# Cross-attention with relative positions followed by a top-1 mixture of experts

A Trainium2 kernel in raw Bass, and a series of changes to it. Each change is traced through the code, then its result is given.

The kernel handles 64 batches as G = 4 groups of 16, and `schedule()` builds one list of items that the engines' loops walk, each issuing its own share of an item. For each group the inputs are loaded in two halves of 512 tokens, `x` is normalised, both are transposed and projected, and the queries and keys are split into bf16 parts and stacked into `q_st` and `k_st`. For a `scores` item PE adds content, position and mask matmuls into one PSUM bank of `score`, and DVE then reduces that bank into `colmax`. The items `rows`, `shift` and `pv` carry the softmax and the product with the values, and the later items do the projection, the second norm, the gate and the experts' two layers. Named semaphores in `S` order the engines, and PSUM banks 6 and 7 are handed between producer and reader by `full` and `free`.

## The inputs

The reference program's inputs, by name, type and shape:

~~~text
x: float32 [64, 64, 128]
ctx_1024: float32 [64, 64, 128]
mask_1xSxS2_bf1: bool [1, 64, 64]
L0_xattn_w_q: float32 [128, 128]
L0_xattn_w_k: float32 [128, 128]
L0_xattn_w_v: float32 [128, 128]
L0_xattn_w_p: float32 [128, 128]
L0_xattn_w_o: float32 [128, 128]
L0_xattn_b_u: float32 [16, 8]
L0_xattn_b_v: float32 [16, 8]
L0_ffn_Wg: float32 [128, 8]
L0_ffn_bg: float32 [8]
L0_ffn_W1: float32 [8, 128, 128]
L0_ffn_b1: float32 [8, 128]
L0_ffn_W2: float32 [8, 128, 128]
L0_ffn_b2: float32 [8, 128]
~~~

## The kernel

This version passes the check below. Parts that the changes do not touch are left out, as marked.

~~~python
from contextlib import ExitStack
import concourse.bass as bass
from concourse import mybir
F32 = mybir.dt.float32
BF16 = mybir.dt.bfloat16
U8 = mybir.dt.uint8
ALU = mybir.AluOpType
ACT = mybir.ActivationFunctionType
AX = mybir.AxisListType.X
B, T, D = 64, 64, 128
H, DK = 16, 8
HP = H // 2
E = 8
GB = 16
G = B // GB
GT = GB * T
HT = GT // 2
TT = HT // 128
NT = GT // 128
IH = 16
NM = H // 4
NQ = G * NM
NU = 2 * NQ
EPS = 1e-5
SCALE = float(DK) ** -0.5
NEG = 1e30
Q_PART = (0, 0, 0, 1, 1, 2)
K_PART = (0, 1, 2, 0, 1, 0)
NS = len(Q_PART)
RUNS_K = ((0, 3, 0, 1), (3, 2, 0, 1), (5, 1, 0, 1))
RUNS_Q = ((0, 3, 0, 0), (3, 2, 1, 0), (5, 1, 2, 0))
KC = NS * 2 * DK
KB = KC + 6
VW = DK + 1
def schedule():
    GAP = (0, None)
    def front(k):
        items = []
        for hf in range(2):
            items += [(0, ("load", k, hf)), (0, ("ln1", k, hf)), (9, ("cT", k, hf)), GAP, (9, ("xT", k, hf)),
                      (9, ("k", k, hf)), GAP, (9, ("q", k, hf)), (14, ("v", k, hf)), GAP]
        return items + [(0, ("stack", k))]
    def post(k):
        items = [(0, ("norm", k, hf)) for hf in range(2)] + [GAP]
        for hf in range(2):
            items += [(0, ("load_x1", k, hf)), (9, ("aT", k, hf)), GAP, (14, ("proj", k, hf)), (0, ("ln2", k, hf)),
                      GAP, GAP, (9, ("x2T", k, hf)), GAP, (5, ("gate", k, hf)), GAP, (5, ("ohT", k, hf)), GAP]
            items += [(3, ("sel", k, hf, e)) for e in range(3)]
            items += [(0, ("pick", k, hf, "up", e)) for e in range(2)] + [GAP]
            for e in range(E):
                if e + 3 < E:
                    items.append((3, ("sel", k, hf, e + 3)))
                if e + 2 < E:
                    items.append((0, ("pick", k, hf, "up", e + 2)))
                items.append((9, ("up", k, hf, e)))
            items.append((2, ("gelu", k, hf)))
            items += [(0, ("pick", k, hf, "down", e)) for e in range(2)] + [GAP]
            for e in range(E):
                if e + 2 < E:
                    items.append((0, ("pick", k, hf, "down", e + 2)))
                items.append((9, ("down", k, hf, e)))
            items += [(2, ("y", k, hf)), GAP, (9, ("out", k, hf))]
        return items
    def fill(out, items, share):
        cost = 0
        while items and cost < share:
            c, item = items.pop(0)
            if item is None:
                break
            out.append(item)
            cost += c
    def worth(items):
        return sum(c for c, _ in items)
    out = []
    for _, item in front(0):
        if item == ("xT", 0, 0):
            out.append(("setup", 0))
        if item == ("v", 0, 0):
            out.append(("zeros", 0))
        if item is not None:
            out.append(item)
    for g in range(G + 1):
        ahead = front(g + 1) if g + 1 < G else []
        behind = post(g - 1) if g else []
        if g == G:
            out += [("shift", NU - 1), ("pv", NQ - 1)] + [item for _, item in behind if item]
            break
        slots = 4 * NM
        for s in range(slots):
            u, half = 2 * NM * g + s // 2, s % 2
            out.append(("scores", u, half))
            if half == 0 and u % 2 and u >= 3:
                out.append(("pv", (u - 3) // 2))
            if half == 1 and u:
                out.append(("shift", u - 1))
            fill(out, ahead, worth(ahead) / max(slots * 3 // 4 - s, 1))
            if s >= 2:
                fill(out, behind, worth(behind) / (slots - s))
            if half == 1:
                out.append(("rows", u))
        out += [item for _, item in ahead + behind if item]
    return out
MISC = ("xT", "cT", "q", "k", "v", "aT", "proj", "x2T", "gate", "ohT", "sel", "out")
def xattn_moe_kernel(nc, x, ctx_in, mask, w_q, w_k, w_v, w_p, w_o, b_u, b_v, Wg, bg, W1, b1, W2, b2,
                     c_ident, c_pe, c_small, c_shift, c_perm, c_ones, out):
    steps = schedule()
    turn = {item: n for n, item in enumerate(i for i in steps if i[0] in MISC)}
    x_t = x.rearrange("(k b) t d -> k (b t) d", b=GB).rearrange("k (c n p) d -> (k c) p n d", c=2, p=128)
    c_t = ctx_in.rearrange("(k b) t d -> k (b t) d", b=GB).rearrange("k (c n p) d -> (k c) p n d", c=2, p=128)
    o_t = out.rearrange("(k b) t d -> k (b t) d", b=GB).rearrange("k (c n p) d -> (k c) p n d", c=2, p=128)
    q_dram = nc.dram_tensor("q_parts", (G, 3, D, GT), BF16, kind="Internal").ap()
    k_dram = nc.dram_tensor("k_parts", (G, 3, D, GT), BF16, kind="Internal").ap()
    p_dram = nc.dram_tensor("p_parts", (3, D, 128), BF16, kind="Internal").ap()
    c_dram = nc.dram_tensor("c_parts", (3, H, 128), BF16, kind="Internal").ap()
    ctx = ExitStack()
    with ctx:
        def sb(name, shape, dt=F32):
            return ctx.enter_context(nc.sbuf_tensor(name, shape, dt))
        def sem(name):
            return ctx.enter_context(nc.semaphore(name))
# ... lines 121 to 189 left out
        xn2 = sb("xn2", [128, TT, D])
        x2T = sb("x2T", [128, HT])
        logit = sb("logit", [128, TT, E])
        top = sb("top", [128, TT])
        first = sb("first", [128, TT])
        is_top = sb("is_top", [128, TT, E])
        key = sb("key", [128, TT, E])
        onehot = sb("onehot", [128, TT, 3, E])
        ohT = sb("ohT", [3 * E, HT], BF16)
        chosen = sb("chosen", [128, E, HT], BF16)
        hid = sb("hid", [128, HT])
        yT = sb("yT", [128, HT])
        ps = ctx.enter_context(nc.psum_tensor("ps", [128, 8, 512], F32))
        score = [[ps[:, 2 * p + ih, :] for ih in range(2)] for p in range(2)]
        row_ps = ps[:, 4, 0:64]
        pv_ps = ps[:, 4, 64:64 + NT * 4 * VW]
        ffn_ps = ps[:, 5, :]
        misc = [ps[:, 6, :], ps[:, 7, :]]
        names = """mhalf first_consts late_consts w_perm b_ps b_perm ones consts zeroed val_zeroed prep bias_heads rev ph_rev ph_cst rev_split cst_split bias_split p_out c_out pos_in bias_in
            x_in c_in stats mv vare rstd xn xT cT cT_used qf qh r1q qm ql kf kh r1k km kl q_out k_out q_in0 q_in1 q_in2 k_in0 k_in1 k_in2 v_in
            scored colmaxed rows rowmaxed rowmax_h shift_v shift_x shifted prob pv att
            rden attn_n aT x_res x1 stats2 mv2 vare2 rstd2 xn2 x2T logit top is_top key first onehot ohT
            chosen picked_v picked_p up down hid yT y_out stored0 stored1 full0 full1 free0 free1 ffn_full ffn_free proj_done
            xT_used q_done k_done gated hid_used yT_used aT_used""".split()
        S = {n: sem("s_" + n) for n in names}
        full = [S["full0"], S["full1"]]
        free = [S["free0"], S["free1"]]
        q_in = [S[f"q_in{i}"] for i in range(3)]
        k_in = [S[f"k_in{i}"] for i in range(3)]
        stored = [S["stored0"], S["stored1"]]
        N_CONST = 11
        def fill_wait(eng, item):
            n = turn[item] if isinstance(item, tuple) else item
            if n >= 2:
                eng.wait_ge(free[n % 2], n // 2)
            return misc[n % 2], full[n % 2]
        def read_wait(eng, item):
            n = turn[item] if isinstance(item, tuple) else item
            eng.wait_ge(full[n % 2], n // 2 + 1)
            return misc[n % 2], free[n % 2]
        def pick(eng, done, what, c, e, n):
            eng.wait_ge(S["chosen"], E * c + e + 1)
            if what == "up":
                eng.wait_ge(S["x2T"], c + 1)
                src = x2T
            else:
                eng.wait_ge(S["hid"], c + 1)
                src = hid
            if n >= 2:
                m = n - 2
                half, kind, i = m // E, (m // (E // 2)) % 2, m % (E // 2)
                eng.wait_ge(S[("up", "down")[kind]], E * half + 2 * i + e % 2 + 1)
            eng.tensor_tensor(picked[:, 2 * (e % 2) + n % 2, :], src[:], chosen[:, e, :], ALU.mult).then_inc(done, 1)
        block = ctx.enter_context(nc.Block())
        @block.sync
        def _(sp):
            for dst, src in ((ident[:], c_ident), (wq_in, w_q), (wk_in, w_k), (wv[:], w_v)):
                sp.dma_start(dst, src).then_inc(S["first_consts"], 16)
            sp.dma_start(x_in[:], x_t[0]).then_inc(S["x_in"], 16)
            sp.dma_start(c_in[:], c_t[0]).then_inc(S["c_in"], 16)
            for dst, src in ((small[:], c_small), (perm, c_perm),
# ... lines 251 to 254 left out
                             (b12[:, 0, :], b1), (b12[:, 1, :], b2)):
                sp.dma_start(dst, src).then_inc(S["consts"], 16)
            for i in range(3):
                sp.dma_start(q_st[i][KC:KB, :, :, :], c_ones.bitcast(BF16)).then_inc(S["ones"], 16)
            for item in steps:
                what, k = item[0], item[1]
                if what == "load":
                    c = 2 * k + item[2]
                    if c:
                        sp.wait_ge(S["xn"], c * TT)
                        sp.dma_start(x_in[:], x_t[c]).then_inc(S["x_in"], 16)
                        sp.wait_ge(S["cT"], c)
                        sp.dma_start(c_in[:], c_t[c]).then_inc(S["c_in"], 16)
                    if c == 1:
                        sp.wait_ge(S["rev_split"], 4)
                        sp.dma_start(p_dram.rearrange("s p t -> p s t"), rev_part[:]).then_inc(S["p_out"], 16)
                        sp.wait_ge(S["cst_split"], 4)
                        sp.dma_start(c_dram.rearrange("s h t -> h s t"), cst_part[:]).then_inc(S["c_out"], 16)
                        sp.wait_ge(S["bias_split"], 4)
                        for s in range(3):
                            sp.dma_start(b12_rows[s * E:(s + 1) * E, :, :], b12_part[:, :, s, :])\
                              .then_inc(S["bias_in"], 16)
                        sp.wait_ge(S["p_out"], 16)
                        for h2 in range(2):
                            for s, n_slot, part, step in RUNS_K:
                                r = (h2 * NS + s) * DK
                                for mh in range(2):
                                    src = p_dram[part:part + n_slot, 64 * mh + 32 * h2:64 * mh + 32 * h2 + 32]
                                    sp.dma_start(pos[r:r + n_slot * DK, 4 * mh:4 * mh + 4, :],
                                                 src.rearrange("s (d q) t -> s d q t", q=4))\
                                      .then_inc(S["pos_in"], 16)
                        sp.wait_ge(S["c_out"], 16)
                        sp.dma_start(pos[KC:KB, :, :], c_dram.rearrange("s (h2 q) t -> (s h2) q t", h2=2))\
                          .then_inc(S["pos_in"], 16)
                elif what == "stack":
                    sp.wait_ge(S["qh"], 2 * k + 2)
# ... lines 291 to 299 left out
                    if k == 0:
                        sp.wait_ge(S["zeroed"], 3)
                    for m in range(2):
                        n = 2 * k + m
                        if n >= 3:
                            sp.wait_ge(S["scored"], 2 * NM * (n - 2))
                        for h2 in range(2):
                            rows = slice(64 * m + 32 * h2, 64 * m + 32 * h2 + 32)
# ... lines 308 to 336 left out
            def inverse_root(c, stat, variance, scaled, root, suffix):
                pool.wait_ge(S["mv" + suffix], TT * (c + 1))
                if c:
                    pool.wait_ge(S["rstd" + suffix], c)
                    pool.wait_ge(S["xn" + suffix], TT * c)
                pool.tensor_scalar(scaled[:], variance, EPS, None, ALU.add).then_inc(S["vare" + suffix], 1)
                pool.wait_ge(S["vare" + suffix], c + 1)
                if c == 0:
                    pool.wait_ge(S["mhalf"], 1)
                pool.tensor_tensor(root[:], scaled[:], mhalf[:], ALU.pow).then_inc(S["rstd" + suffix], 1)
# ... lines 347 to 378 left out
        def _(act):
            for item in steps:
# ... lines 381 to 413 left out
                elif what in ("q", "k"):
# ... lines 415 to 422 left out
                    if k and hf == 0:
                        act.wait_ge(S[what + "_out"], 16 * k)
                    act.activation(part[:, 0, cols], bank, func, **args).then_inc(S[what + "h"], 1)
                    act.wait_ge(S[what + "h"], c + 1)
                    act.sem_inc(done, 1)
                elif what == "v" :
                    bank, done = read_wait(act, item)
                    if k >= 2:
                        act.wait_ge(S["pv"], NM * (k - 1))
                    if c == 0:
                        act.wait_ge(S["val_zeroed"], 6)
                    for bp in range(2):
                        for hpar in range(2):
# ... lines 436 to 443 left out
                elif what == "aT":
                    bank, done = read_wait(act, item)
                    if c:
                        act.wait_ge(S["proj_done"], c)
                    act.activation(aT[:], bank, ACT.Copy).then_inc(S["aT"], 1)
                    act.wait_ge(S["aT"], c + 1)
                    act.sem_inc(done, 1)
                elif what == "x2T":
                    bank, done = read_wait(act, item)
                    if c:
                        act.wait_ge(S["gated"], c)
                        act.wait_ge(S["picked_v"], E * (c - 1) + E // 2)
                        act.wait_ge(S["picked_p"], E * (c - 1) + E // 2)
                    act.activation(x2T[:], bank, ACT.Copy).then_inc(S["x2T"], 1)
                    act.wait_ge(S["x2T"], c + 1)
                    act.sem_inc(done, 1)
                elif what == "ohT":
                    bank, done = read_wait(act, item)
                    if c:
                        act.wait_ge(S["ffn_full"], 2 * c)
                    act.activation(ohT[:], bank[0:3 * E, :], ACT.Copy).then_inc(S["ohT"], 1)
                    act.wait_ge(S["ohT"], c + 1)
                    act.sem_inc(done, 1)
                elif what == "sel":
                    e = item[3]
                    bank, done = read_wait(act, item)
                    if c:
                        act.wait_ge(S["picked_p" if e % 2 else "picked_v"], E * (c - 1) + E // 2 + e // 2 + 1)
                    act.activation(chosen[:, e, :], bank, ACT.Copy).then_inc(S["chosen"], 1)
                    act.wait_ge(S["chosen"], E * c + e + 1)
# ... lines 474 to 486 left out
        def _(dve):
            dve.wait_ge(S["first_consts"], 16 * 4)
            def permute(dst, src):
                for hpar in range(2):
                    for mh in range(2):
                        o = dst[:, 64 * mh:64 * mh + 64].rearrange("k (r hpar ml) -> k hpar ml r", hpar=2, ml=2)
                        i = src[:, 64 * hpar + 32 * mh:64 * hpar + 32 * mh + 32].rearrange("k (ml r) -> k ml r", ml=2)
                        dve.tensor_copy(o[:, hpar, :, :], i).then_inc(S["w_perm"], 1)
            permute(wq, wq_in)
            permute(wk, wk_in)
            def setup():
                dve.wait_ge(S["consts"], 16 * N_CONST)
                permute(wp, wp_in)
                dve.wait_ge(S["b_ps"], 1)
                dve.tensor_copy(b_perm[:], score[0][0][:, 0:2]).then_inc(S["b_perm"], 1)
                dve.tensor_copy(ident_h[:], ident[:]).then_inc(S["prep"], 1)
                dve.tensor_copy(shift_sel[:], shift_f).then_inc(S["prep"], 1)
                dve.tensor_copy(mask_f[:], mask_u[:]).then_inc(S["prep"], 1)
                dve.wait_ge(S["b_perm"], 1)
                dve.tensor_tensor(bias_diff[:], b_perm[:, 1:2], b_perm[:, 0:1], ALU.subtract).then_inc(S["prep"], 1)
                dve.wait_ge(S["prep"], 4)
                dve.tensor_scalar(bias_heads[:], head_of, bias_diff[:, 0:1], None, ALU.mult)\
                   .then_inc(S["bias_heads"], 1)
                for h2 in range(2):
                    dve.tensor_scalar(mask_neg[:, h2, :], mask_f[0:64, :], 1.0, NEG, ALU.subtract, ALU.mult)\
                       .then_inc(S["prep"], 1)
                dve.tensor_reduce(any_key[:, 0:1], mask_f[:], AX, ALU.max).then_inc(S["prep"], 1)
                dve.wait_ge(S["prep"], 7)
                dve.reciprocal(any_key[:, 1:2], any_key[:, 0:1]).then_inc(S["prep"], 1)
                dve.wait_ge(S["prep"], 8)
                dve.tensor_tensor(any_key[:, 2:3], any_key[:, 0:1], any_key[:, 1:2], ALU.mult).then_inc(S["prep"], 1)
                dve.wait_ge(S["ph_rev"], 1)
                dve.tensor_copy(rev[:, 0, :], score[0][1][:, 0:128]).then_inc(S["rev"], 1)
                dve.wait_ge(S["rev"], 1)
                split(rev[:, 0, :], rev[:, 1, :], [rev_part[:, s, :] for s in range(3)], S["rev_split"], 0)
                dve.wait_ge(S["ph_cst"], 1)
                dve.tensor_copy(cst[:, 0, :], score[1][0][0:H, 0:128]).then_inc(S["rev"], 1)
                dve.wait_ge(S["rev"], 2)
                split(cst[:, 0, :], cst[:, 1, :], [cst_part[:, s, :] for s in range(3)], S["cst_split"], 0)
                split(b12[:], b12_rest[:], [b12_part[:, :, s, :] for s in range(3)], S["bias_split"], 0)
            def zeros():
                for i in range(3):
                    dve.memset(q_st[i][0:KC, :, :, :], 0.0).then_inc(S["zeroed"], 1)
                    if i < 2:
                        dve.memset(val[i][:], 0.0).then_inc(S["val_zeroed"], 1)
                        dve.wait_ge(S["val_zeroed"], 3 * i + 1)
                        for hpar in range(2):
                            dve.memset(val[i][64 * hpar:64 * hpar + 64, :, :, hpar * VW + DK], 1.0)\
                               .then_inc(S["val_zeroed"], 1)
            def split(whole, rest, parts, done, n):
                dve.tensor_copy(parts[0], whole).then_inc(done, 1)
                dve.wait_ge(done, n + 1)
                dve.tensor_tensor(rest, whole, parts[0], ALU.subtract).then_inc(done, 1)
                dve.wait_ge(done, n + 2)
                dve.tensor_copy(parts[1], rest).then_inc(done, 1)
                dve.wait_ge(done, n + 3)
                dve.tensor_tensor(parts[2], rest, parts[1], ALU.subtract).then_inc(done, 1)
            def norm_stats(c, tiles, stat, agg, suffix):
                if c:
                    dve.wait_ge(S["xn" + suffix], TT * c)
                    dve.wait_ge(S["rstd" + suffix], c)
                for t in range(TT):
                    dve.bn_stats(stat[:, t, :], tiles(t)).then_inc(S["stats" + suffix], 1)
                for t in range(TT):
                    dve.wait_ge(S["stats" + suffix], TT * c + t + 1)
                    dve.bn_aggr(agg[:, t, :], stat[:, t, :]).then_inc(S["mv" + suffix], 1)
            def norm_apply(c, tiles, agg, root, dst, suffix):
                dve.wait_ge(S["rstd" + suffix], c + 1)
                dve.wait_ge(S["mv" + suffix], TT * (c + 1))
                for t in range(TT):
                    dve.tensor_scalar(dst[:, t, :], tiles(t), agg[:, t, 0:1], root[:, t:t + 1],
                                      ALU.subtract, ALU.mult).then_inc(S["xn" + suffix], 1)
            for item in steps:
                what, k = item[0], item[1]
                if what == "setup":
                    setup()
                    continue
                if what == "zeros":
                    zeros()
                    continue
                if what == "scores":
                    u = k
                    if u >= 2:
                        dve.wait_ge(S["rows"], u - 1)
                    for ih in (item[2],):
                        dve.wait_ge(S["scored"], 2 * u + ih + 1)
                        dve.tensor_reduce(colmax[:, u % 2, ih * 16:(ih + 1) * 16],
                                          score[u % 2][ih].rearrange("p (b i) -> p b i", i=32), AX, ALU.max,
                                          apply_transpose=True).then_inc(S["colmaxed"], 1)
                    continue
                if what == "rows":
                    u = k
                    dve.wait_ge(S["rows"], u + 1)
                    if u:
                        dve.wait_ge(S["shift_v"], u)
                    dve.tensor_reduce(rowmax[:], row_ps.rearrange("p (jh i) -> p i jh", jh=2), AX, ALU.max)\
                       .then_inc(S["rowmaxed"], 1)
                    dve.wait_ge(S["rowmaxed"], u + 1)
                    dve.tensor_copy(rowmax_h[:], rowmax[:]).then_inc(S["rowmax_h"], 1)
                    dve.wait_ge(S["rowmax_h"], u + 1)
# ... lines 587 to 602 left out
                elif what in ("q", "k"):
# ... lines 604 to 606 left out
                    if c:
                        dve.wait_ge(S[what + "l"], c)
                    dve.tensor_tensor(rest[:], full_f[:], part[:, 0, cols], ALU.subtract).then_inc(S["r1" + what], 1)
                    dve.wait_ge(S["r1" + what], c + 1)
                    if k and hf == 0:
                        dve.wait_ge(S[what + "_out"], 16 * k)
                    dve.tensor_copy(part[:, 1, cols], rest[:]).then_inc(S[what + "m"], 1)
                elif what == "norm":
                    dve.wait_ge(S["att"], NM * (k + 1))
                    sums = att[:, hf * TT:(hf + 1) * TT, :, :].rearrange("p n h (hpar v) -> p (n h hpar) v", hpar=2)
                    if c:
# ... lines 618 to 638 left out
                elif what == "ln2":
                    norm_stats(c, lambda t: x1[:, hf, t, :], stats2, mv2, "2")
                    if c:
                        dve.wait_ge(S["x2T"], c)
                    norm_apply(c, lambda t: x1[:, hf, t, :], mv2, rstd2, xn2, "2")
                elif what == "gate":
# ... lines 645 to 647 left out
                    else:
                        dve.wait_ge(S["late_consts"], 16 * 5)
                    dve.tensor_tensor(logit[:], bank[:, 0:TT * E].rearrange("p (n e) -> p n e", e=E),
                                      bg_row[:].unsqueeze(1).broadcast_to([128, TT, E]), ALU.add)\
# ... lines 652 to 664 left out
                    if c:
                        dve.wait_ge(S["ohT"], c)
                    for s in range(3):
                        last = dve.tensor_tensor(onehot[:, :, s, :], key[:],
# ... lines 669 to 680 left out
        def _(pe):
            def setup():
                pe.wait_ge(S["consts"], 16 * N_CONST)
                pe.matmul(score[0][0][:, 0:2], perm, b_uv[:], start=True, stop=True).then_inc(S["b_ps"], 1)
                pe.wait_ge(S["w_perm"], 12)
                pe.matmul(score[0][1][:, 0:128], wp, pe_rev, start=True, stop=True).then_inc(S["ph_rev"], 1)
                pe.wait_ge(S["bias_heads"], 1)
                pe.wait_ge(S["rev"], 1)
                pe.matmul(score[1][0][0:H, 0:128], bias_heads[:], rev[:, 0, :], start=True, stop=True)\
                  .then_inc(S["ph_cst"], 1)
            def transposes(item, tiles, rows=128):
                bank, done = fill_wait(pe, item)
                for t in range(TT):
                    last = pe.transpose(bank[0:rows, t * 128:(t + 1) * 128], tiles(t), ident[:])
                return last, done
# ... lines 696 to 700 left out
                if v:
                    pe.wait_ge(S["att"], v)
                for b in range(GB):
                    r = 64 * (b % 2)
                    for h2 in range(2):
                        at = ((b // 2) * 2 + h2) * 2 * VW
                        last = pe.matmul(pv_ps[r:r + 64, at:at + 2 * VW], prob[:, v % 2, h2 * GB + b, :],
                                         val[g % 2][:, b, 2 * m + h2, :], start=True, stop=True)
                last.then_inc(S["pv"], 1)
            for item in steps:
                what, k = item[0], item[1]
                if what == "setup":
                    setup()
                elif what == "scores":
                    u = k
                    v, ih = divmod(u, 2)
                    n, ml = divmod(v, NM // 2)
                    m = v % NM
                    if ih == 0 and ml == 0 and item[2] == 0:
                        pe.wait_ge(q_in[n % 3], 16 * 6 * (n // 3 + 1))
                        pe.wait_ge(k_in[n % 3], 16 * 6 * (n // 3 + 1))
                    if u == 0 and item[2] == 0:
                        pe.wait_ge(S["prep"], 7)
                        pe.wait_ge(S["rev"], 2)
                        pe.wait_ge(S["pos_in"], 16 * 13)
                        pe.wait_ge(S["ones"], 16 * 3)
                    if u >= 2:
                        pe.wait_ge(S["prob"], 2 * (u - 2) + item[2] + 1)
                    qs, ks = q_st[n % 3], k_st[n % 3]
                    for iq in (item[2],):
                        bank = score[u % 2][iq]
                        i0 = (2 * ih + iq) * IH
                        rows = [bank[64 * hpar:64 * hpar + 64, :].rearrange("p (h2 b i) -> p h2 b i", h2=2, b=GB)
                                for hpar in range(2)]
                        query = [qs[:, 2 * hpar + ml, :, :].rearrange("p h2 (b t) -> p h2 b t", b=GB)
                                 for hpar in range(2)]
                        for b in range(GB):
                            for hpar in range(2):
                                pe.matmul(rows[hpar][:, :, b, :], ks[0:KC, 2 * hpar + ml, b * T:(b + 1) * T],
                                          query[hpar][0:KC, :, b, i0:i0 + IH], start=(b == 0), stop=False,
                                          skip_group_check=True)
                        for i in range(IH):
                            t = T - 1 - i0 - i
                            for hpar in range(2):
                                pe.matmul(rows[hpar][:, :, :, i], pos[0:KB, 4 * (m // 2) + 2 * hpar + ml, t:t + T],
                                          query[hpar][0:KB, :, :, i0 + i], start=False, stop=False,
                                          skip_group_check=True)
                        pe.matmul(bank, mask_neg[:].rearrange("p a j -> p (a j)"),
                                  ident_h[0:64, i0:i0 + IH].unsqueeze(1).broadcast_to([64, 2 * GB, IH]),
                                  start=False, stop=True, skip_group_check=True).then_inc(S["scored"], 1)
                elif what == "rows":
                    u = k
                    pe.wait_ge(S["colmaxed"], 2 * (u + 1))
                    if u >= 3:
                        pe.wait_ge(S["att"], (u - 1) // 2)
                    for h2 in range(2):
                        r = slice(64 * h2, 64 * h2 + 64)
                        for part in range(2):
                            o = slice(64 * h2 + 32 * part, 64 * h2 + 32 * part + 32)
                            last = pe.matmul(row_ps[o, :], colmax[r, u % 2, :], ident[r, r], start=True, stop=True)
                    last.then_inc(S["rows"], 1)
                elif what == "pv":
                    pv(k)
                elif what == "shift":
                    u = k
                    pe.wait_ge(S["shift_x"], 2 * (u + 1))
                    for ih in range(2):
                        last = pe.matmul(score[u % 2][ih], shift_sel[:], shift_x[:, u % 2, ih, :, :], start=False,
# ... lines 769 to 772 left out
                else:
                    hf = item[2]
                    c = 2 * k + hf
                    if what == "xT":
                        pe.wait_ge(S["xn"], TT * (c + 1))
                        if c == 0:
                            pe.wait_ge(S["first_consts"], 16 * 4)
                        last, done = transposes(item, lambda t: xn[:, t, :])
                        last.then_inc(done, 1)
# ... lines 782 to 787 left out
                    elif what == "q":
                        bank, done = fill_wait(pe, item)
                        pe.wait_ge(S["xT"], c + 1)
                        if c == 0:
                            pe.wait_ge(S["w_perm"], 8)
                        pe.matmul(bank, wq[:], xT[:], start=True, stop=True).then_inc(done, 1)
                        pe.wait_ge(done, turn[item] // 2 + 1)
                        pe.sem_inc(S["q_done"], 1)
                    elif what == "k":
                        bank, done = fill_wait(pe, item)
                        pe.wait_ge(S["cT"], c + 1)
                        pe.matmul(bank, wk[:], cT[:], start=True, stop=True).then_inc(done, 1)
                    elif what == "v":
                        bank, done = fill_wait(pe, item)
# ... lines 802 to 813 left out
                    elif what == "proj":
                        bank, done = fill_wait(pe, item)
                        pe.wait_ge(S["aT"], c + 1)
                        if c == 0:
                            pe.wait_ge(S["late_consts"], 16 * 5)
                        for t in range(TT):
                            last = pe.matmul(bank[:, t * 128:(t + 1) * 128], aT[:, t * 128:(t + 1) * 128], wo[:],
# ... lines 821 to 828 left out
                    elif what == "gate":
                        bank, done = fill_wait(pe, item)
                        pe.wait_ge(S["x2T"], c + 1)
                        for t in range(TT):
                            last = pe.matmul(bank[:, t * E:(t + 1) * E], x2T[:, t * 128:(t + 1) * 128], wg[:],
# ... lines 834 to 841 left out
                    elif what == "sel":
                        e = item[3]
                        bank, done = fill_wait(pe, item)
                        pe.wait_ge(S["ohT"], c + 1)
                        pe.matmul(bank, ident_h[0:E, e:e + 1].broadcast_to([E, 128]), ohT[0:E, :], start=True, stop=True).then_inc(done, 1)
                    elif what in ("up", "down"):
                        e = item[3]
                        n = (E // 2) * (2 * c + (what == "down")) + e // 2
                        pe.wait_ge(S["picked_p" if e % 2 else "picked_v"], n + 1)
                        if e == 0:
                            if what == "down":
# ... lines 853 to 891 left out
_INS = ["x", "ctx_1024", "mask_1xSxS2_bf1", "L0_xattn_w_q", "L0_xattn_w_k", "L0_xattn_w_v", "L0_xattn_w_p",
        "L0_xattn_w_o", "L0_xattn_b_u", "L0_xattn_b_v", "L0_ffn_Wg", "L0_ffn_bg", "L0_ffn_W1", "L0_ffn_b1",
        "L0_ffn_W2", "L0_ffn_b2"]
def kernel(**inputs):
# ... lines 896 to 901 left out
    def give(name, a):
        arrays[name] = a
        args.append(nc.dram_tensor(name, a.shape, _mybir.dt.from_np(a.dtype), kind="ExternalInput").ap())
# ... lines 905 to 909 left out
    args.append(nc.dram_tensor("out_0_dram", (B, T, D), _mybir.dt.float32, kind="ExternalOutput").ap())
# ... lines 911 to 914 left out
~~~

## The check

Each version is built for the chip and then run in the instruction-level simulator with its race detector on. The run must end, and the outputs must be finite and agree with the reference within bounds. A version can fail by a data race (a PSUM bank conflict among them), a semaphore race, a deadlock, NaN or inf, wrong values, a read of memory that it has not written, or a refusal by the build. The simulator fills memory that was never written with NaN and refuses most reads of bytes that still belong to an earlier tile.

## Change 1, to the kernel above

~~~diff
--- before.py
+++ after.py
@@ -734,14 +734,14 @@
                                 for hpar in range(2)]
                         query = [qs[:, 2 * hpar + ml, :, :].rearrange("p h2 (b t) -> p h2 b t", b=GB)
                                  for hpar in range(2)]
-                        for b in range(GB):
-                            for hpar in range(2):
-                                pe.matmul(rows[hpar][:, :, b, :], ks[0:KC, 2 * hpar + ml, b * T:(b + 1) * T],
-                                          query[hpar][0:KC, :, b, i0:i0 + IH], start=(b == 0), stop=False,
+                        for hpar in range(2):
+                            for b in range(GB):
+                                pe.matmul(rows[hpar][:, :, b, :], ks[0:KB, 2 * hpar + ml, b * T:(b + 1) * T],
+                                          query[hpar][0:KB, :, b, i0:i0 + IH], start=(b == 0), stop=False,
                                           skip_group_check=True)
-                        for i in range(IH):
-                            t = T - 1 - i0 - i
-                            for hpar in range(2):
+                        for hpar in range(2):
+                            for i in range(IH):
+                                t = T - 1 - i0 - i
                                 pe.matmul(rows[hpar][:, :, :, i], pos[0:KB, 4 * (m // 2) + 2 * hpar + ml, t:t + T],
                                           query[hpar][0:KB, :, :, i0 + i], start=False, stop=False,
                                           skip_group_check=True)
~~~

The change makes `hpar` the outer loop of the content and position matmuls in `scores`, and widens the content contraction from rows `0:KC` to `0:KB` of `ks` and `query`. Two things are to be checked: whether rows `KC:KB` of every `k_st` hold zeros when the content matmuls read them, and whether each `start=(b == 0)` matmul clears only its own `hpar` half of `bank`.

KC is 6 * 2 * 8 = 96 and KB is 102, so `ks[0:KB, ...]` takes in rows 96 to 101. At u = 0 the `scores` branch waits for `q_in[0]`, which counts the queries, for `k_in[0]` at 16 * 6, and for `prep`, `rev`, `pos_in` and `ones`. Six transfers are the three runs of `RUNS_K` for two `h2`; their 3 + 2 + 1 slots of 8 rows, twice, make 96 rows. The 13 of `pos_in` fill `pos`, the three of `ones` fill `q_st[i][KC:KB]`, and the seven of `prep` and two of `rev` are DVE constants.

`zeros` raises `zeroed` three times for `q_st[i][0:KC]` and `val_zeroed` six times for `val`. Every count is used up by other bytes. The first content matmul therefore reads six rows of `k_st[0]` that hold the simulator's fill and not zeros, and the read fails as one of unwritten memory.

`rows[0]` is partitions 0 to 63 and `rows[1]` 64 to 127. A starting matmul clears written-bits only in the quadrants it writes, so the second place holds.

Verdict: it reads memory that it has not written, or goes out of bounds.

Result: the version read memory that it had not written, or went out of bounds.

~~~text
RuntimeError: Attempt to read data for sbuf tensor k_st0 (id: 53) accessed memory that's partially uninitialized
~~~

## Change 2, to the kernel above

~~~diff
--- before.py
+++ after.py
@@ -21,6 +21,7 @@
 NM = H // 4
 NQ = G * NM
 NU = 2 * NQ
+PV_AT, SHIFT_AT = 5, 7
 EPS = 1e-5
 SCALE = float(DK) ** -0.5
 NEG = 1e30
@@ -33,20 +34,21 @@
 KB = KC + 6
 VW = DK + 1
 def schedule():
-    GAP = (0, None)
+    GAP = 3 * [(0, None)]
     def front(k):
         items = []
         for hf in range(2):
-            items += [(0, ("load", k, hf)), (0, ("ln1", k, hf)), (9, ("cT", k, hf)), GAP, (9, ("xT", k, hf)),
-                      (9, ("k", k, hf)), GAP, (9, ("q", k, hf)), (14, ("v", k, hf)), GAP]
+            items += [(0, ("load", k, hf)), (0, ("ln1", k, hf)), (9, ("cT", k, hf))] + GAP + [(9, ("xT", k, hf)),
+                      (9, ("k", k, hf))] + GAP + [(9, ("q", k, hf)), (14, ("v", k, hf))] + GAP
         return items + [(0, ("stack", k))]
     def post(k):
-        items = [(0, ("norm", k, hf)) for hf in range(2)] + [GAP]
+        items = [(0, ("norm", k, hf)) for hf in range(2)] + GAP
         for hf in range(2):
-            items += [(0, ("load_x1", k, hf)), (9, ("aT", k, hf)), GAP, (14, ("proj", k, hf)), (0, ("ln2", k, hf)),
-                      GAP, GAP, (9, ("x2T", k, hf)), GAP, (5, ("gate", k, hf)), GAP, (5, ("ohT", k, hf)), GAP]
+            items += [(0, ("load_x1", k, hf)), (9, ("aT", k, hf))] + GAP + [(14, ("proj", k, hf)), (0, ("ln2", k, hf))]
+            items += GAP + GAP + [(9, ("x2T", k, hf))] + GAP + [(5, ("gate", k, hf))] + GAP + [(5, ("ohT", k, hf))]
+            items += GAP
             items += [(3, ("sel", k, hf, e)) for e in range(3)]
-            items += [(0, ("pick", k, hf, "up", e)) for e in range(2)] + [GAP]
+            items += [(0, ("pick", k, hf, "up", e)) for e in range(2)] + GAP
             for e in range(E):
                 if e + 3 < E:
                     items.append((3, ("sel", k, hf, e + 3)))
@@ -54,12 +56,12 @@
                     items.append((0, ("pick", k, hf, "up", e + 2)))
                 items.append((9, ("up", k, hf, e)))
             items.append((2, ("gelu", k, hf)))
-            items += [(0, ("pick", k, hf, "down", e)) for e in range(2)] + [GAP]
+            items += [(0, ("pick", k, hf, "down", e)) for e in range(2)] + GAP
             for e in range(E):
                 if e + 2 < E:
                     items.append((0, ("pick", k, hf, "down", e + 2)))
                 items.append((9, ("down", k, hf, e)))
-            items += [(2, ("y", k, hf)), GAP, (9, ("out", k, hf))]
+            items += [(2, ("y", k, hf))] + GAP + [(9, ("out", k, hf))]
         return items
     def fill(out, items, share):
         cost = 0
@@ -85,18 +87,18 @@
         if g == G:
             out += [("shift", NU - 1), ("pv", NQ - 1)] + [item for _, item in behind if item]
             break
-        slots = 4 * NM
+        slots = 16 * NM
         for s in range(slots):
-            u, half = 2 * NM * g + s // 2, s % 2
-            out.append(("scores", u, half))
-            if half == 0 and u % 2 and u >= 3:
+            u, half, part = 2 * NM * g + s // 8, s // 4 % 2, s % 4
+            if s % 8 == PV_AT and u % 2 and u >= 3:
                 out.append(("pv", (u - 3) // 2))
-            if half == 1 and u:
+            if s % 8 == SHIFT_AT and u:
                 out.append(("shift", u - 1))
+            out.append(("scores", u, half, part))
             fill(out, ahead, worth(ahead) / max(slots * 3 // 4 - s, 1))
-            if s >= 2:
+            if s > 8 + PV_AT:
                 fill(out, behind, worth(behind) / (slots - s))
-            if half == 1:
+            if s % 8 == 7:
                 out.append(("rows", u))
         out += [item for _, item in ahead + behind if item]
     return out
@@ -565,6 +567,8 @@
                     zeros()
                     continue
                 if what == "scores":
+                    if item[3] != 3:
+                        continue
                     u = k
                     if u >= 2:
                         dve.wait_ge(S["rows"], u - 1)
@@ -716,25 +720,25 @@
                     v, ih = divmod(u, 2)
                     n, ml = divmod(v, NM // 2)
                     m = v % NM
-                    if ih == 0 and ml == 0 and item[2] == 0:
+                    if ih == 0 and ml == 0 and item[2:] == (0, 0):
                         pe.wait_ge(q_in[n % 3], 16 * 6 * (n // 3 + 1))
                         pe.wait_ge(k_in[n % 3], 16 * 6 * (n // 3 + 1))
-                    if u == 0 and item[2] == 0:
+                    if u == 0 and item[2:] == (0, 0):
                         pe.wait_ge(S["prep"], 7)
                         pe.wait_ge(S["rev"], 2)
                         pe.wait_ge(S["pos_in"], 16 * 13)
                         pe.wait_ge(S["ones"], 16 * 3)
-                    if u >= 2:
+                    if u >= 2 and item[3] == 0:
                         pe.wait_ge(S["prob"], 2 * (u - 2) + item[2] + 1)
                     qs, ks = q_st[n % 3], k_st[n % 3]
-                    for iq in (item[2],):
+                    for iq, part in (item[2:],):
                         bank = score[u % 2][iq]
                         i0 = (2 * ih + iq) * IH
                         rows = [bank[64 * hpar:64 * hpar + 64, :].rearrange("p (h2 b i) -> p h2 b i", h2=2, b=GB)
                                 for hpar in range(2)]
                         query = [qs[:, 2 * hpar + ml, :, :].rearrange("p h2 (b t) -> p h2 b t", b=GB)
                                  for hpar in range(2)]
-                        for b in range(GB):
+                        for b in range(part * GB // 2, (part + 1) * GB // 2) if part < 2 else ():
                             for hpar in range(2):
                                 pe.matmul(rows[hpar][:, :, b, :], ks[0:KC, 2 * hpar + ml, b * T:(b + 1) * T],
                                           query[hpar][0:KC, :, b, i0:i0 + IH], start=(b == 0), stop=False,
~~~

The change cuts each `scores` half into four scheduled parts, splits the content loop over the first two, moves `pv` and `shift`, and lets DVE act on part 3 only. Two things are to be checked: whether the moved `shift` and `pv` items leave every engine's waits satisfiable, and whether the position and mask matmuls enter each `bank` once and raise `scored` once per half.

PE now meets `pv` ahead of slot 5 and `shift` of u - 1 ahead of slot 7. `rows` of u - 1 still precedes `shift` of u - 1, which precedes part 0 of unit u + 1 and its `prob` wait. `pv` of v stands in unit 2v + 3, after `shift` of 2v + 1 in unit 2v + 2. `behind` starts at s = 14, after the `pv` at s = 13 that completes the `att` count for `norm`. Neither moved item stands ahead of what PE waits for there.

The content loop has a range by `part`, but `for i in range(IH)` and the mask matmul have no condition. All four parts issue 32 position matmuls and raise `scored`: four per half, not one.

DVE's reduce for u = 0, half 0 waits for `scored` at 1, which part 0 supplies. Position matmuls of later parts still write bank 0, partitions 0 to 127, while DVE may read it. The Trainium skill's page "PSUM — Partial Sum Buffer" says such access is not arbitrated, so this is a race. The terms added four times are a second fault, visible only when outputs are compared.

Verdict: it fails with a data race.

Result: the version failed with a data race.

~~~text
PsumBankConflict: PSUM bank conflict (core 0): DVE READ(ps) and the earlier PE WRITE(ps) both use PSUM bank 0, partitions 0-31, and nothing orders them: the earlier instruction is PE instruction #146 and engine DVE is only synchronized with PE instructions through #80. Two engines may not access one 2048-byte PSUM bank within the same 32-partition quadrant at the same time, reads included and whether or not their bytes overlap (here partitions 0-63 on PE and 0-127 on DVE): the bank is one single-ported RAM per partition and the hardware does not arbitrate. On trn2 the NEFF runs to completion and NRT reports TRAINIUM_NC_ERROR_TYPE_PSUM_COLLISION (NRT_EXEC_COMPLETED_WITH_ERR, code 1004), a colliding read can return corrupted data and a colliding Activation or DVE write is mostly dropped; measured for every pairing of a PE write, an Activation read or write and a DVE read or write in one block, clean across quadrants and across banks. Order the two with a semaphore wait, or put them on different banks. (neuron-cc's scheduler fences such pairs, in a pass concourse does not run; Tile serializes the accesses to each PSUM bank.)
[cut]
~~~

## Change 3, to the kernel above

~~~diff
--- before.py
+++ after.py
@@ -205,7 +205,7 @@
         pv_ps = ps[:, 4, 64:64 + NT * 4 * VW]
         ffn_ps = ps[:, 5, :]
         misc = [ps[:, 6, :], ps[:, 7, :]]
-        names = """mhalf first_consts late_consts w_perm b_ps b_perm ones consts zeroed val_zeroed prep bias_heads rev ph_rev ph_cst rev_split cst_split bias_split p_out c_out pos_in bias_in
+        names = """mhalf first_consts late_consts w_perm b_ps b_perm ones consts zeroed k_zeroed val_zeroed prep bias_heads rev ph_rev ph_cst rev_split cst_split bias_split p_out c_out pos_in bias_in
             x_in c_in stats mv vare rstd xn xT cT cT_used qf qh r1q qm ql kf kh r1k km kl q_out k_out q_in0 q_in1 q_in2 k_in0 k_in1 k_in2 v_in
             scored colmaxed rows rowmaxed rowmax_h shift_v shift_x shifted prob pv att
             rden attn_n aT x_res x1 stats2 mv2 vare2 rstd2 xn2 x2T logit top is_top key first onehot ohT
@@ -527,6 +527,7 @@
             def zeros():
                 for i in range(3):
                     dve.memset(q_st[i][0:KC, :, :, :], 0.0).then_inc(S["zeroed"], 1)
+                    dve.memset(k_st[i][KC:KB, :, :], 0.0).then_inc(S["k_zeroed"], 1)
                     if i < 2:
                         dve.memset(val[i][:], 0.0).then_inc(S["val_zeroed"], 1)
                         dve.wait_ge(S["val_zeroed"], 3 * i + 1)
@@ -724,6 +725,7 @@
                         pe.wait_ge(S["rev"], 2)
                         pe.wait_ge(S["pos_in"], 16 * 13)
                         pe.wait_ge(S["ones"], 16 * 3)
+                        pe.wait_ge(S["k_zeroed"], 3)
                     if u >= 2:
                         pe.wait_ge(S["prob"], 2 * (u - 2) + item[2] + 1)
                     qs, ks = q_st[n % 3], k_st[n % 3]
@@ -734,14 +736,14 @@
                                 for hpar in range(2)]
                         query = [qs[:, 2 * hpar + ml, :, :].rearrange("p h2 (b t) -> p h2 b t", b=GB)
                                  for hpar in range(2)]
-                        for b in range(GB):
-                            for hpar in range(2):
-                                pe.matmul(rows[hpar][:, :, b, :], ks[0:KC, 2 * hpar + ml, b * T:(b + 1) * T],
-                                          query[hpar][0:KC, :, b, i0:i0 + IH], start=(b == 0), stop=False,
+                        for hpar in range(2):
+                            for b in range(GB):
+                                pe.matmul(rows[hpar][:, :, b, :], ks[0:KB, 2 * hpar + ml, b * T:(b + 1) * T],
+                                          query[hpar][0:KB, :, b, i0:i0 + IH], start=(b == 0), stop=False,
                                           skip_group_check=True)
-                        for i in range(IH):
-                            t = T - 1 - i0 - i
-                            for hpar in range(2):
+                        for hpar in range(2):
+                            for i in range(IH):
+                                t = T - 1 - i0 - i
                                 pe.matmul(rows[hpar][:, :, :, i], pos[0:KB, 4 * (m // 2) + 2 * hpar + ml, t:t + T],
                                           query[hpar][0:KB, :, :, i0 + i], start=False, stop=False,
                                           skip_group_check=True)
~~~

The change zeroes rows `KC:KB` of each `k_st` under a new semaphore `k_zeroed`, contracts the content matmuls over `0:KB`, and makes `hpar` the outer loop. Two things are to be checked: whether rows `KC:KB` of `k_st` are zero at every content matmul that reads them, and whether each `start=(b == 0)` matmul leaves the other `hpar` half of `bank` accumulating.

`zeros` issues three memsets of `k_st[i][KC:KB, :, :]`, rows 96 to 101, each raising `k_zeroed` by one. PE waits for 3 in the branch `u == 0 and item[2] == 0`, ahead of the first content matmul. The count is reached without PE's scores: `zeros` precedes `("v", 0, 0)`, and its inner waits, `val_zeroed` at 1 and 4, follow its own memsets. The six transfers that `k_in` counts are three runs of `RUNS_K` for two `h2`, 96 rows in all, so refills stop at KC and the zeros stay. Against the finite `c_ones` rows of `query` they add 0.

`rows[0]` is partitions 0 to 63 and `rows[1]` 64 to 127; each content matmul writes 64 partitions and 32 columns. The Trainium skill's page "PSUM — Partial Sum Buffer" says a starting matmul clears the bits of its bank only in the 32-partition quadrants it writes. With `hpar` outer, b = 0 still comes first in its half, and the start for `hpar` 1 leaves the bits of partitions 0 to 63 set. The other fifteen overwrite cleared columns, 32 each and 512 with those of b = 0, and the position and mask matmuls add.

Verdict: it passes the check.

Result: the version passed the check.

## Change 4, on top of change 3

~~~diff
--- before.py
+++ after.py
@@ -205,7 +205,7 @@
         pv_ps = ps[:, 4, 64:64 + NT * 4 * VW]
         ffn_ps = ps[:, 5, :]
         misc = [ps[:, 6, :], ps[:, 7, :]]
-        names = """mhalf first_consts late_consts w_perm b_ps b_perm ones consts zeroed k_zeroed val_zeroed prep bias_heads rev ph_rev ph_cst rev_split cst_split bias_split p_out c_out pos_in bias_in
+        names = """mhalf first_consts late_consts w_perm b_ps b_perm ones consts zeroed val_zeroed prep bias_heads rev ph_rev ph_cst rev_split cst_split bias_split p_out c_out pos_in bias_in
             x_in c_in stats mv vare rstd xn xT cT cT_used qf qh r1q qm ql kf kh r1k km kl q_out k_out q_in0 q_in1 q_in2 k_in0 k_in1 k_in2 v_in
             scored colmaxed rows rowmaxed rowmax_h shift_v shift_x shifted prob pv att
             rden attn_n aT x_res x1 stats2 mv2 vare2 rstd2 xn2 x2T logit top is_top key first onehot ohT
@@ -527,7 +527,6 @@
             def zeros():
                 for i in range(3):
                     dve.memset(q_st[i][0:KC, :, :, :], 0.0).then_inc(S["zeroed"], 1)
-                    dve.memset(k_st[i][KC:KB, :, :], 0.0).then_inc(S["k_zeroed"], 1)
                     if i < 2:
                         dve.memset(val[i][:], 0.0).then_inc(S["val_zeroed"], 1)
                         dve.wait_ge(S["val_zeroed"], 3 * i + 1)
@@ -725,7 +724,6 @@
                         pe.wait_ge(S["rev"], 2)
                         pe.wait_ge(S["pos_in"], 16 * 13)
                         pe.wait_ge(S["ones"], 16 * 3)
-                        pe.wait_ge(S["k_zeroed"], 3)
                     if u >= 2:
                         pe.wait_ge(S["prob"], 2 * (u - 2) + item[2] + 1)
                     qs, ks = q_st[n % 3], k_st[n % 3]
@@ -738,8 +736,8 @@
                                  for hpar in range(2)]
                         for hpar in range(2):
                             for b in range(GB):
-                                pe.matmul(rows[hpar][:, :, b, :], ks[0:KB, 2 * hpar + ml, b * T:(b + 1) * T],
-                                          query[hpar][0:KB, :, b, i0:i0 + IH], start=(b == 0), stop=False,
+                                pe.matmul(rows[hpar][:, :, b, :], ks[0:KC, 2 * hpar + ml, b * T:(b + 1) * T],
+                                          query[hpar][0:KC, :, b, i0:i0 + IH], start=(b == 0), stop=False,
                                           skip_group_check=True)
                         for hpar in range(2):
                             for i in range(IH):
~~~

The change removes the semaphore `k_zeroed`, its memset and its wait, and returns the content matmuls to rows `0:KC`, keeping `hpar` as the outer loop. Two things are to be checked: whether each `start=(b == 0)` matmul leaves the sums of the other `hpar` half of `bank` intact, and whether every row of `k_st` that a remaining matmul reads has been written.

`rows[0]` is partitions 0 to 63 of `bank` and `rows[1]` 64 to 127. A content matmul has 64 stationary columns, `b * T:(b + 1) * T`, so it writes 64 partitions, two whole quadrants, and 32 columns. A starting matmul clears the written-bits of its 2 KiB bank only in the quadrants it writes. `hpar` 0 runs b = 0 to 15, one clear and then 16 * 32 = 512 columns; `hpar` 1 does so on the other two quadrants, and the sums of partitions 0 to 63 keep their set bits. The position and mask matmuls have `start=False` and add to both halves.

The content matmuls contract `ks[0:KC]`, 96 rows. PE waits for `k_in` at 16 * 6: three runs of `RUNS_K` for two `h2` are six transfers, and 6 slots of 8 rows, twice, are those 96 rows. The matmuls that reach KB read `pos` and `query`, whose rows 96 to 101 come from the thirteenth `pos_in` DMA and from `ones`. The name, the increments and the wait of `k_zeroed` leave together, so no wait lacks its raiser.

Verdict: it passes the check.

Result: the version passed the check.
